# A change to a kernel

A Trainium2 kernel in raw Bass. Each change is traced through the code before it is run; then its result is given, and at the end why.

## The inputs

The reference program's inputs, by name, type and shape:

~~~text
x: float32 [2, 2048, 512]
cond_512: float32 [2, 256]
itok_BxS_0_999: int32 [2, 2048]
itok_BxS_0_4: int32 [2, 2048]
cond_64: float32 [2, 64]
fside_Bx32_0: float32 [2, 32]
mask_BxS_ik0: int32 [2, 2048]
L0_cond_weight: float32 [512, 512]
L0_cond_bias: float32 [512]
L0_cond_affine_w: float32 [512, 256]
L0_cond_affine_b: float32 [512]
L0_attn_alpha: float32 [1, 1, 512]
L0_attn_fc_w: float32 [512, 512]
L0_attn_fc_b: float32 [512]
L0_attn_fc_r_w: float32 [512, 512]
L0_attn_fc_r_b: float32 [512]
L0_attn_fc_i_w: float32 [512, 512]
L0_attn_fc_i_b: float32 [512]
L0_attn_fc_gate_w: float32 [512, 512]
L0_attn_fc_gate_b: float32 [512]
L0_attn_norm_w: float32 [512]
L0_attn_norm2_w: float32 [512]
L0_attn_mlp_gate_w: float32 [1536, 512]
L0_attn_mlp_gate_b: float32 [1536]
L0_attn_mlp_fc_w: float32 [1536, 512]
L0_attn_mlp_fc_b: float32 [1536]
L0_attn_out_w: float32 [512, 1536]
L0_attn_out_b: float32 [512]
L0_cond2_pw_g: float32 [500, 512]
L0_cond2_pw_b: float32 [500, 512]
L0_cond2_cp_g: float32 [5, 512]
L0_cond2_cp_b: float32 [5, 512]
L0_cond2_tm_g: float32 [5, 512]
L0_cond2_tm_b: float32 [5, 512]
L0_cond2_ms_g: float32 [3, 512]
L0_cond2_ms_b: float32 [3, 512]
L0_cond2_mem_W1: float32 [256, 512]
L0_cond2_mem_b1: float32 [512]
L0_cond2_mem_W2: float32 [512, 512]
L0_cond2_mem_b2: float32 [512]
L0_cond2_mem_g: float32 [512]
L0_cond2_mem_be: float32 [512]
L0_cond2_noi_W1: float32 [64, 512]
L0_cond2_noi_b1: float32 [512]
L0_cond2_noi_W2: float32 [512, 512]
L0_cond2_noi_b2: float32 [512]
L0_cond2_noi_g: float32 [512]
L0_cond2_noi_be: float32 [512]
L0_cond2_res_W1: float32 [32, 512]
L0_cond2_res_b1: float32 [512]
L0_cond2_res_W2: float32 [512, 512]
L0_cond2_res_b2: float32 [512]
L0_cond2_res_g: float32 [512]
L0_cond2_res_be: float32 [512]
L0_cond2_int_W1: float32 [3072, 512]
L0_cond2_int_b1: float32 [512]
L0_cond2_int_W2: float32 [512, 512]
L0_cond2_int_b2: float32 [512]
L0_cond2_int_g: float32 [512]
L0_cond2_int_be: float32 [512]
L0_cond2_aw: float32 [6]
L0_ffn_rhs: float32 [512, 512]
~~~

## The kernel

This version passes the check below. Parts that the changes do not touch are left out, as marked.

~~~python
import concourse.bass as bass
from concourse import mybir
from contextlib import ExitStack
F32 = mybir.dt.float32
F32R = mybir.dt.float32r
BF16 = mybir.dt.bfloat16
I32 = mybir.dt.int32
ALU = mybir.AluOpType
ACT = mybir.ActivationFunctionType
AX = mybir.AxisListType
RMAX = bass.bass_isa.ReduceOp.max
P = 128
D = 512
KT = D // P
BATCH, SEQ = 2, 2048
TOK = BATCH * SEQ
BT = 512
NB = TOK // BT
BPB = SEQ // BT
TT = BT // P
# ... lines 21 to 23 left out
NCP, NMS = 5, 3
# ... lines 25 to 36 left out
    _at += _w
NVEC = _at
PASSES = [(0, 0), (0, 1), (1, 0)]
KB = 1024
O2, Z0, G1, F1, O1, F2, G2, XT_AT, O0 = (KB * n for n in (120, 162, 32, 48, 64, 80, 96, 112, 16))
HR_AT, HF_AT, Z1, PR_AT, RSTD_AT, F0, G0, GG_AT, PF_AT, SMALL_AT = (KB * n for n in (0, 136, 144, 152, 160, 170, 186, 202, 204, 206))
HALF = 8 * KB
A_AT = tuple(KB * n for n in (104, 120, 128, 96, 152, 80, 88))
B_AT = tuple(KB * n for n in (162, 170, 178, 186, 194, 136, 144))
PAIR_AT, OUT_AT, COPY_AT = 0, 112 * KB, 64 * KB
WB_AT, RAW_AT, SUM_AT = (16 * KB, 48 * KB), (32 * KB, 36 * KB), (40 * KB, 44 * KB)
GELU_AT = tuple(KB * n for n in (30, 62, 76, 78))
ROOT_AT, FIRST_ROOT_AT = (160 * KB, 202 * KB), (160 * KB, 94 * KB)
LATE_AT = (96 * KB, 98 * KB)
# ... lines 51 to 74 left out
    return OB * (n // FT) + (OB if n % FT == FT - 1 else n % FT + 1)
def adaln_attn_ffn_kernel(nc, ins, out):
    xT = ins["xT"].rearrange("(k p) t -> p k t", p=P)
    out_v = out.rearrange("b s c -> (b s) c").rearrange("(n p) c -> p n c", p=P)
    hs2_d = nc.dram_tensor("hs2_d", (D, TOK), F32, kind="Internal").ap().rearrange("(k p) t -> p k t", p=P)
    p_d = nc.dram_tensor("p_d", (F, TOK), F32, kind="Internal").ap().rearrange("(j p) t -> p j t", p=P)
    x1_d = nc.dram_tensor("x1_d", (TOK, D), F32, kind="Internal").ap().rearrange("(n p) c -> p n c", p=P)
    x1T_d = nc.dram_tensor("x1T_d", (D, TOK), F32, kind="Internal").ap().rearrange("(k p) t -> p k t", p=P)
    ctx = ExitStack()
    with ctx:
        ps = [ctx.enter_context(nc.psum_tensor(f"bank{i}", [P, 512], F32)) for i in range(8)]
        vec = ctx.enter_context(nc.sbuf_tensor("vec_sb", [P, NVEC], F32))
        ident = ctx.enter_context(nc.sbuf_tensor("ident_sb", [P, P], F32))
        ones_r = ctx.enter_context(nc.sbuf_tensor("ones_mean", [P, P], F32R))
        eps6 = ctx.enter_context(nc.sbuf_tensor("eps6", [P, 8], F32))[:, 0:1]
        def v(name, k=None):
            a, w = VEC[name]
            return vec[:, a:a + w] if k is None else vec[:, a + k:a + k + 1]
        base = nc.sbuf_base
        def at(name, shape, where, dt=F32):
            return nc.alloc_sbuf_tensor_at(name, shape, dt, offset=base + where)
        def following(sems, marks):
            return mlp_half(nc, at, sems, marks, ps, vec, v, ident, ones_r, eps6, ins, xT, hs2_d, x1_d, x1T_d, p_d, out_v)
        with nc.Block() as block:
            attention_half(nc, at, block, following, ps, vec, v, ident, ones_r, eps6, ins, xT, hs2_d)
def two_ahead(eng, first, body):
    first()
    body(0, 0, True, True)
    with eng.Fori(0, NB // 2 - 2) as i:
        body(2 * i + 1, 1, True, True)
# ... lines 105 to 117 left out
def tile_of(tokens, n):
    return tokens[:, bass.ds(n, 1), :].rearrange("p n c -> p (n c)")
def attention_half(nc, at, block, following, ps, vec, v, ident, ones_r, eps6, ins, xT, hs2_d):
    sems = []
    mem = ExitStack()
    with mem:
        def sb(name, shape, dt=F32):
            return mem.enter_context(nc.sbuf_tensor(name, shape, dt))
        def sem(name):
            sems.append(nc.alloc_semaphore(name))
            return sems[-1]
        with nc.sbuf_tensor("attn_stage", [P, 5, 2, KT, D], F32) as stage:
# ... lines 130 to 189 left out
        C, HS, R, I = ps[0:2], ps[2:4], ps[4:6], ps[6:8]
# ... lines 191 to 194 left out
        mlp = following(sems, {"projected": y_ps, "h_high": h_high, "h_low": h_low, "hs": hs_ps, "r": r_ps, "i": i_ps,
# ... lines 196 to 198 left out
        def _(sp):
            def load(b):
                if not (isinstance(b, int) and b == 0):
                    sp.wait_ge(x_low, KT * b)
                sp.dma_start(xin[:], xT[:, :, bass.ts(b, BT)]).then_inc(x_loaded, 16)
            early_block, early, run = mlp["sync"](sp)
            def body(b, q, nxt, nxt2):
# ... lines 206 to 212 left out
                sp.dma_start(hs2_d[:, :, bass.ts(b, BT)], u[:]).then_inc(hs2_stored, 16)
            def load_weights(n):
                sp.dma_start(raw[:, n], ins[names[n]].rearrange("(k p) o -> p k o", p=P)).then_inc(w_loaded[n], 16)
            def prepare():
                sp.dma_start(vec[:], ins["vec"]).then_inc(s_vec, 16)
                sp.dma_start(condT, ins["condT"]).then_inc(s_cond, 16)
                sp.dma_start(aff, ins["affT"].rearrange("(k p) o -> p k o", p=P)).then_inc(s_aff, 16)
# ... lines 220 to 226 left out
                sp.dma_start(ident[:], ins["ident"]).then_inc(s_ident, 16)
# ... lines 228 to 231 left out
        def _(pe):
            early, run = mlp["tensor"](pe)
# ... lines 234 to 271 left out
            def mean_square_early(b, dst):
                pe.wait_ge(sq_add, 3 * (b + 1))
                pe.matmul(dst[:], ones_r[:].bitcast(F32), hf[:, 0, :], start=True, stop=True).then_inc(ms_ps, 1)
            def mean_square(b, q):
                pe.wait_ge(sq_high, b - 1)
                pe.wait_ge(sq_low, b - 1)
                pe.matmul(C[0][:], ones_r[:], hr[:, q, 0, 0, :], start=True, stop=False)
                pe.matmul(C[0][:], ones_r[:], hr[:, q, 1, 0, :], start=False, stop=True).then_inc(ms_ps, 1)
# ... lines 280 to 368 left out
        def _(act):
# ... lines 370 to 389 left out
            def sum_high(b, q):
                act.wait_ge(g_ps, KT * (b - 1))
                act.wait_ge(sq_add, 3 * (b + 1))
                act.activation(hr[:, q, 0, 0, :], hf[:, 0, :], ACT.Copy).then_inc(sq_high, 1)
            def root(b):
                act.wait_ge(ms_ps, b + 1)
                act.wait_ge(h_full, KT * b)
                act.activation(rstd[:], C[0][:], ACT.Sqrt, bias=eps6).then_inc(rms, 1)
            def h_parts(b, q):
                if not (isinstance(b, int) and b < 2):
                    act.wait_ge(g_ps, KT * (b - 1))
                for k in range(KT):
                    act.wait_ge(h_full, KT * b + k + 1)
                    act.activation(hr[:, q, 0, k, :], hf[:, k, :], ACT.Copy).then_inc(h_high, 1)
# ... lines 404 to 469 left out
            def split_high(n, ks=range(KT)):
                act.wait_ge(w_loaded[n], 16)
                for k in ks:
                    act.activation(parts[n][:, 0, k], raw[:, n, k], ACT.Copy, scale=w_scale(n, k)).then_inc(w_high, 1)
            def x_early(b):
                act.wait_ge(x_loaded, 16 * (b + 1))
                act.wait_ge(s_sty, BATCH)
                for k in range(KT):
                    act.activation(XP[b][:, 0, k, :], xin[:, k, :], ACT.Copy, scale=sty[:, k, 0:1]).then_inc(x_high, 1)
# ... lines 479 to 485 left out
            def prepare():
                act.dma_start(raw[:, 0], ins[names[0]].rearrange("(k p) o -> p k o", p=P)).then_inc(w_loaded[0], 16)
# ... lines 488 to 507 left out
                act.activation(rstd[:], MS0[:], ACT.Sqrt, bias=eps6).then_inc(rms, 1)
# ... lines 509 to 516 left out
        def _(pool):
            early, run = mlp["gpsimd"](pool)
# ... lines 519 to 540 left out
        def _(dve):
            early, run = mlp["vector"](dve)
# ... lines 543 to 658 left out
            def prepare():
# ... lines 660 to 666 left out
                dve.memset(eps6, 1e-6)
                dve.memset(tr[:], 1.0 / D)
                link(dve.memset(keep[:], 1.0))
                link(dve.tensor_copy(ones_r[:], tr[:, 0:P]))
# ... lines 671 to 712 left out
                normalise(0, 0)
                h_low_parts(0, 0)
                split_low(3)
                clip(1, 1, [1])
                split_low(4)
            two_ahead(dve, prepare, body)
            run()
def mlp_half(nc, at, sems, att, ps, vec, v, ident, ones_r, eps6, ins, xT, hs2_d, x1_d, x1T_d, p_d, out_v):
    spent = list(sems)
    def sem(name):
        return nc.alloc_semaphore(name)
    def early_sem(name):
        spent.append(sem(name))
        return spent[-1]
    hop = [[at(f"h2_parts{p}_{o}", [P, 2, 2, BT], where, F32R) for o, where in enumerate(region)]
           for p, region in enumerate((A_AT, B_AT))]
    tsum = [{o: at(f"h2_sum{p}_{o}", [P, 2, BT], region[T4] if o == T2 else region[o] + 4 * KB) for o in (T1, T2, T3, T4)}
            for p, region in enumerate((A_AT, B_AT))]
    sq = [[at(f"h2_squares{p}_{n}", [P, KT, BT], region[T3 + n]) for n in range(2)] for p, region in enumerate((A_AT, B_AT))]
    su = [[at(f"square_sum_parts{p}_{n}", [P, 2, BT], region[T3 + n] + 2 * KB, F32R) for n in range(2)]
# ... lines 733 to 738 left out
    cp = [[at(f"product_copy{s}_{n}", [P, BT], COPY_AT + 2 * KB * (3 * s + n)) for n in range(3)] for s in range(2)]
    gl = [at(f"gelu2_{n}", [P, BT], GELU_AT[n]) for n in range(4)]
    po = [at(f"product_out{n}", [P, BT], OUT_AT + 2 * KB * n) for n in range(4)]
    weights = [ins["mlp_gate_g"], ins["mlp_fc_g"]]
    names = ["mlp_gate_b", "mlp_fc_b"]
    X, Y, Z = (ps[0], ps[4]), (ps[1], ps[5]), (ps[2], ps[3])
    MS = [(ps[0], ps[1])] + [(ps[6], ps[7])] * 3
# ... lines 746 to 758 left out
    ow = [at(f"mlp_out_w{n}", [P, 2, KT, D], where, F32R) for n, where in enumerate((G2, F2, O2))]
    oraw = [at(f"raw_out{n}", [P, KT, D], where + HALF) for n, where in enumerate((G2, F2, O2))]
    PT_AT = [HR_AT + 2 * KB * n for n in range(4)] + [GG_AT, PF_AT]
    NPT = len(PT_AT)
    pt = [at(f"p_tile{n}", [P, BT], where) for n, where in enumerate(PT_AT)]
    NPR = 4
    pr = [at(f"p_parts{n}", [P, 2, BT], where, F32R)
          for n, where in enumerate((HR_AT + 8 * KB, HR_AT + 12 * KB, PR_AT, PR_AT + 4 * KB))]
    zt = [at("hs2_even", [P, KT, BT], O1), at("hs2_odd", [P, KT, BT], Z1)]
    xt = at("x_columns", [P, KT, BT], XT_AT)
    rows_of = [at("x1_rows", [P, TT, D], HF_AT)] * (NB - 2) + [at("x1_rows_late", [P, TT, D], G2)]
    o_loaded = [sem(f"mlp_out_w_loaded{n}") for n in range(3)]
    o_hi, o_lo = sem("mlp_out_w_high"), sem("mlp_out_w_low")
    p_loaded = [sem(f"p_loaded{n}") for n in range(NPT)]
    p_high, p_low, o_ps = sem("p_high"), sem("p_low"), sem("mlp_out_ps")
    t_ps, t_evac, t_stored = sem("x1_tok_ps"), sem("x1_tok_evac"), sem("x1_tok_stored")
    x_loaded, x_stored = sem("xt_loaded"), sem("x1_stored")
    zt_loaded = (sem("hs2_again0"), sem("hs2_again1"))
    r1, r2 = sem("mlp_added"), sem("hs2_added")
    ACC = [ps[0:4], ps[4:8]]
    TOK_PE = {2: 0, 3: 1, 4: 2, 5: 3}
    TOK_ACT = {5: 0, 6: 1, 7: 2, 8: 3}
    R2_AT = {9: (0, 1), 10: (2, 3)}
    ADD_AT = 2
    HEAD = 3
    OUT_W = (NG - 7, NG - 5, NG - 3)
    def hook_bank(j):
        return (ps[6:8] if j < 8 else ps[2:4])[(j + 1) % 2]
    def hooks_at(b, j, late):
        s = FT * (b - LAST_FIRST) + j
        return [n for n in range(FT) if (min(HOOK[n] + 2, 3 * FT - 1) if late else HOOK[n]) == s]
    last_of = {"out": o_ps, "tokens": t_ps, "tok_evac": t_evac, "tok_stored": t_stored, "x1": r1, "hs2": r2,
# ... lines 791 to 796 left out
    ffn = conditioned_ffn(nc, at, cleared, ps, vec, v, ident, ones_r, ins, x1_d, x1T_d, xt, out_v)
# ... lines 798 to 807 left out
    def sync_program(sp):
        last_small, last_w1, last_c_rows, last_w2, last_slots, last_late_slots, last_early, last_run = ffn["sync"](sp, last_of)
        def load_pair(u):
            for n in range(2):
                sp.dma_start(z[:, n], hs2_d[:, :, bass.ts(2 * u + n, BT)]).then_inc(z_loaded[n], 16)
        def load_raw(k, n):
            sp.dma_start(raw[k][:], weights[k][CHUNK[n]]).then_inc(raw_loaded[k], 16)
        def store(visit, n):
            quad, pair, chunk = VISITS[visit]
            m, half_of = TILES[n]
            sp.dma_start(p_d[:, 2 * chunk + m, bass.ts(4 * quad + 2 * pair + half_of, BT)], po[n][:])\
              .then_inc(po_stored[n], 16)
        def early_block():
            sp.wait_ge(att["projected"], KT * NB)
            sp.wait_ge(att["stored"], 16 * 2)
            load_pair(0)
        def early():
            sp.wait_ge(att["r"], KT * NB)
# ... lines 826 to 834 left out
        def next_pair(u):
            sp.wait_ge(hop_lo, NO * (u - 1) + READY[B22])
            sp.wait_ge(t_sum, 4 * u)
            sp.wait_ge(att["stored"], 16 * 2 * (u + 1))
            load_pair(u)
        def visit(i):
# ... lines 841 to 852 left out
            if i == FIRST[3] // 2 + 1:
                sp.wait_ge(p_ps[4], FIRST[3])
                for c in range(3):
                    sp.dma_start(oraw[c][:], ins["out_wT"].rearrange("(k p) o -> p k o", p=P)[:, c * KT:(c + 1) * KT])\
                      .then_inc(o_loaded[c], 16)
            for t in range(3):
                sp.wait_ge(p_mul, 3 * i + t + 1)
                store(i, t)
        def load_hs2(b):
            sp.dma_start(zt[b % 2][:], hs2_d[:, :, bass.ts(b, BT)]).then_inc(zt_loaded[b % 2], 16)
        def body(b):
            if b == 0:
                sp.wait_ge(p_end, NV)
                store(NV - 1, 3)
                sp.wait_ge(p_ps[4], NG)
# ... lines 868 to 875 left out
                last_small()
            if b == NB - 2:
                last_slots()
            if b:
                sp.wait_ge(r1, KT * b)
                sp.dma_start(x1T_d[:, :, bass.ts(b - 1, BT)], xt[:]).then_inc(x_stored, 16)
                sp.wait_ge(x_stored, 16 * b)
                sp.wait_ge(t_ps, TT * b)
            sp.dma_start(xt[:], xT[:, :, bass.ts(b, BT)]).then_inc(x_loaded, 16)
            if b == LAST_FIRST:
                last_w1()
                last_w2()
                last_c_rows()
            if b:
                sp.wait_ge(t_evac, TT * b)
                sp.dma_start(x1_d[:, bass.ds(TT * (b - 1), TT), :], rows_of[b - 1][:]).then_inc(t_stored, 16)
            if b == NB - 2:
                last_late_slots()
            if b == NB - 1:
                last_early()
# ... lines 896 to 902 left out
    def tensor_program(pe):
        last_early, ready, last_run = ffn["tensor"](pe, last_of, hook_bank)
        def mean_square(u, n):
            pe.wait_ge(su_lo, 2 * u + n + 1)
            if u == 1:
                pe.wait_ge(att["gelu"], KT * NB)
            elif u > 1:
                pe.wait_ge(rms, 2 * u - 1 + n)
            pe.matmul(MS[u][n][:], ones_r[:], su[u % 2][n][:, 0, :], start=True, stop=False)
            pe.matmul(MS[u][n][:], ones_r[:], su[u % 2][n][:, 1, :], start=False, stop=True).then_inc(ms_ps, 1)
# ... lines 913 to 926 left out
        def group(g):
# ... lines 928 to 930 left out
            if g == 0:
                pe.wait_ge(rms, 2)
                pe.wait_ge(att["u"], KT * NB)
            elif g == 1:
                pe.wait_ge(att["gelu"], KT * (NB - 1) + 1)
# ... lines 936 to 941 left out
            if g == 1:
                pe.wait_ge(att["gelu"], KT * (NB - 1) + 2)
# ... lines 944 to 960 left out
        def project_out(b, j):
# ... lines 962 to 966 left out
            for c in range(KT):
                if j == 0:
                    if b == 0:
                        pe.wait_ge((gelu, c12, c11, c11)[c], (4 * NV, NG - 1, NG - 1, NG)[c])
                    elif b == 1:
                        pe.wait_ge((p_end, c12, rms, rms)[c], (NV, NG, 2 * 4, 2 * 4)[c])
                    else:
                        pe.wait_ge(r1, KT * (b - 2) + c + 1)
                        pe.wait_ge(t_evac, TT * (b - 1))
                    if b == NB - 1 and c == 2:
                        ready(7)
                        ready(8)
                for m, (s, w) in enumerate(PASSES):
                    i = pe.matmul(ACC[b % 2][c][:], ow[j // KT][:, s, j % KT, c * P:(c + 1) * P], pr[n % NPR][:, w, :],
                                  start=j == 0 and m == 0, stop=j == FT - 1 and m == 2)
                if j == FT - 1 or c == KT - 1:
                    i.then_inc(o_ps, 1)
        def to_tokens(b, t):
            pe.wait_ge(r1, KT * (b + 1))
            if t >= 2:
                pe.wait_ge(t_evac, TT * b + t - 1)
            for k in range(KT):
                i = pe.transpose(ACC[b % 2][t % 2][:, k * P:(k + 1) * P], xt[:, k, t * P:(t + 1) * P], ident[:])
            i.then_inc(t_ps, 1)
        def body(b):
            for j in range(FT):
                project_out(b, j)
                if b == 0 and j == 0:
                    last_product(NG - 1)
                if b and j in TOK_PE:
                    to_tokens(b - 1, TOK_PE[j])
                for n in hooks_at(b, j, False):
                    if n >= 4:
                        ready(n - 1)
                        pe.wait_ge(r1, KT * b)
                        last_early(n)
# ... lines 1003 to 1012 left out
    def scalar_program(act):
        last_early, last_run = ffn["scalar"](act, last_of, hook_bank)
        def squares(u, n):
            act.wait_ge(z_loaded[n], 16 * (u + 1))
            if u == 1:
                act.wait_ge(att["gates"], KT * NB)
# ... lines 1019 to 1022 left out
        def sum_high(u, n):
            act.wait_ge(sq_add, 3 * (2 * u + n + 1))
            act.activation(su[u % 2][n][:, 0, :], sq[u % 2][n][:, 0, :], ACT.Copy).then_inc(su_hi, 1)
        def root(u, n):
            act.wait_ge(ms_ps, 2 * u + n + 1)
            act.wait_ge(h_full, KT * max(2 * u + n - 1, 0))
            act.activation(rstd[u][n][:], MS[u][n][:], ACT.Sqrt, bias=eps6).then_inc(rms, 1)
        def operand_high(u, o):
# ... lines 1031 to 1038 left out
            if u == 0 and o == B11:
                act.wait_ge(att["added"], KT * (NB - 1))
            elif u == 1 and o == B11:
                act.wait_ge(att["stored"], 16 * NB)
            if o == T4:
                act.wait_ge(hop_lo, NO * u + READY[T2])
            act.activation(hop[p][o][:, 0], src, ACT.Copy).then_inc(hop_hi, 1)
        def weights_high(k, n):
# ... lines 1047 to 1049 left out
            else:
                act.wait_ge(att[("hs", "i")[k]], KT * NB)
            act.activation(wb[k][:, 0, A11:S1], raw[k][:, A11:S1], ACT.Copy).then_inc(w_hi[k], 1)
        def weight_sums_high(k, n):
            act.wait_ge(w_sum[k], 4 * (n + 1))
            act.activation(wb[k][:, 0, S1:NM], ws[k][:], ACT.Copy).then_inc(w_hi[k], 1)
        def load_tile(n):
# ... lines 1057 to 1067 left out
            act.dma_start(pt[n % NPT][:], p_d[:, j, bass.ts(b, BT)]).then_inc(p_loaded[n % NPT], 16)
        def tile_high(n):
# ... lines 1070 to 1072 left out
            act.activation(pr[n % NPR][:, 0, :], pt[n % NPT][:], ACT.Copy).then_inc(p_high, 1)
            if n and n + NPT - 1 < NT:
                load_tile(n + NPT - 1)
        def out_weights_high(n):
            act.wait_ge(o_loaded[n], 16)
            act.activation(ow[n][:, 0], oraw[n][:], ACT.Copy).then_inc(o_hi, 1)
# ... lines 1079 to 1132 left out
        def group(g):
# ... lines 1134 to 1143 left out
                copy_6(g)
                for what in w_preps(g):
                    weight_sums_high(*what)
            beside(g)
            if k == 0:
                gelu_of(g, 0)
                gelu_of(g, 1)
        def evacuate_rows(b, t):
            act.wait_ge(t_ps, TT * b + t + 1)
            act.wait_ge(t_stored, 16 * b)
            if b == NB - 2:
                act.wait_ge(o_ps, o_after(FT * (NB - 1) + KT - 1))
            act.activation(rows_of[b][:, t, :], ACC[b % 2][t % 2][:], ACT.Copy).then_inc(t_evac, 1)
        def body(b):
            for j in range(FT):
                n = FT * b + j
                if n >= HEAD:
                    tile_high(n)
                if b and j in TOK_ACT:
                    evacuate_rows(b - 1, TOK_ACT[j])
                for h in hooks_at(b, j, True):
                    last_early(h)
        def early(m):
            if m == -1:
                squares(0, 0)
            elif m == -2:
# ... lines 1170 to 1241 left out
    def vector_program(dve):
# ... lines 1243 to 1265 left out
        def operand_sums(u, part):
            t = tsum[u % 2]
            if part == 0:
                dve.wait_ge(h_full, 2 * KT * (u + 1))
                if u == 1:
                    dve.wait_ge(att["stored"], 16 * NB)
# ... lines 1272 to 1341 left out
        def sum_out(g, t):
# ... lines 1343 to 1348 left out
            elif i == 0:
                dve.wait_ge(att["added"], KT * NB)
# ... lines 1351 to 1436 left out
def conditioned_ffn(nc, at, cleared, ps, vec, v, ident, ones_r, ins, x1_d, x1T_d, xt, out_v):
    def sem(name):
        return nc.alloc_semaphore(name)
# ... lines 1440 to 1500 left out
    c_rows = [at(f"cond_rows{n}", [P, D], O0 + 2 * KB * n) for n in range(3)]
    hid_rows = at("cond_hidden_rows", [P, D], O0 + 6 * KB)
    part_rows = at("cond_part_rows", [P, D], O0 + 8 * KB)
    cv = at("cond_vec", [P, D], O0 + 6 * KB)
    hid = at("cond_hidden", [P, 3, KT, GROUP], O0 + 12 * KB)
    b_col = at("bias_columns", [P, 3, KT, GROUP], O0 + 12 * KB + 1536)
    b16 = at("bias16", [P, 3, KT, NOH], O0 + 15 * KB)
    c_col = at("cond_columns", [P, 3, KT, GROUP], O0 + 10 * KB)
# ... lines 1509 to 1513 left out
    t_hi = at("bias_high", [P, D], F2 + 12 * KB, F32R)
    zero_t = at("zero_row", [P, D], F2 + 14 * KB)
# ... lines 1516 to 1520 left out
    A, ring = ps[4:8], [ps[1], ps[3], ps[0], ps[2]]
# ... lines 1522 to 1550 left out
    setup, SETUP = sem("p_setup"), {"states": 1, "half": 2, "sum": 3, "ident": 4, "tripled": 5, "row": 6}
# ... lines 1552 to 1560 left out
    FRONT = {"h": "th", "t": "tt", "s": "ts"}
# ... lines 1562 to 1594 left out
    def number(kind, t):
        return (kind + "_ps", TT if kind in ("qt", "ff") else KT, t)
    END_QT, END_FF = ring[0:2], ring[2:4]
    LAST_ROWS = TT * (NB - 1)
    FREED = {2: 1, 3: 2, 6: 3, 7: 4}
    def item_no(kind, k):
        return next(n for n, it in enumerate(items) if it[0:2] == (kind, k))
    def bank(kind, k):
        return next(bank_of[n] for n, it in enumerate(items) if it[0] == kind and it[1] == k)
    def x_columns(b, k):
        return xs_first[:, k - 2] if isinstance(b, int) and b == 0 and k >= 2 else xs[:, k % 2]
    def sync_program(sp, mlp):
        def load(b):
            sp.dma_start(x1t[:], x1_d[:, bass.ds(TT * b, TT), :]).then_inc(S["x1_loaded"], 16)
        def load_ids(b):
            sp.dma_start(ids[0:2 * NCP, :], ins["id5"][:, bass.ts(b, BT)].partition_broadcast(2 * NCP))\
              .then_inc(S["ids_loaded"], 16)
            sp.dma_start(ids[2 * NCP:NOH, :], ins["id3"][:, bass.ts(b, BT)].partition_broadcast(2 * NMS))\
              .then_inc(S["ids_loaded"], 16)
            sp.dma_start(ids[NOH:NR, :], ins["batch_id"][:, bass.ts(b, BT)].partition_broadcast(2 * BATCH))\
              .then_inc(S["ids_loaded"], 16)
        def tail(b, nxt2):
            def residual(t):
                if t >= 2:
                    sp.wait_ge(S["added"], TT * (b - 1) + t - 1)
                sp.dma_start(xres[:, t % 2], tile_of(x1_d, TT * (b - 1) + t)).then_inc(res_loaded[t % 2], 16)
# ... lines 1621 to 1625 left out
            for t in range(TT):
                sp.wait_ge(S["added"], TT * (b - 1) + t + 1)
                sp.dma_start(tile_of(out_v, TT * (b - 1) + t), ut[:, t]).then_inc(stored[t], 16)
                if t + 2 < TT:
                    residual(t + 2)
        def last(b):
            for t in range(TT):
                sp.wait_ge(S["end_made"], 2 + t + 1)
                sp.dma_start(tile_of(out_v, TT * (b - 1) + t), ut[:, t]).then_inc(stored[t], 16)
# ... lines 1635 to 1643 left out
        def early_small():
            sp.wait_ge(cleared, 1)
            for name, dst in (("aw", aw[:]), ("rowid", rowid[:]), ("id_pw", id_all[:]), ("id_time", id_row[:]),
                              ("id_scale", id_ms[:])):
                sp.dma_start(dst, ins[name]).then_inc(ld["small"], 16)
            sp.wait_ge(setup, SETUP["states"])
            sp.dma_start(sT[:, :, 0:BATCH], ins["states"].rearrange("p (k b) -> p k b", b=BATCH))\
              .then_inc(ld["mw1"], 16)
            sp.wait_ge(mlp["tok_stored"], 16)
            load(0)
        def early_w1():
            for i in range(3):
                sp.dma_start(mw1[:, W1_ROW[i]:W1_ROW[i] + W1_K[i]],
                             ins[f"W1_{i}"].rearrange("(k p) o -> p k o", p=P)).then_inc(ld["mw1"], 16)
        def early_c_rows():
            sp.dma_start(b16[:], ins["b16"]).then_inc(ld["c_rows"], 16)
            for n in range(3):
                sp.dma_start(c_rows[n][0:3 * BATCH], ins["cond_rows"][:, n]).then_inc(ld["c_rows"], 16)
        def early_w2():
            for i in range(3):
                sp.dma_start(mw2[i][:], ins[f"W2_{i}"].rearrange("(k p) o -> p k o", p=P)).then_inc(ld["mw2"], 16)
# ... lines 1665 to 1671 left out
        def early():
            sp.wait_ge(mlp["hs2"], KT * NB)
            for k in range(2, KT):
                sp.dma_start(xs_first[:, k - 2], x1T_d[:, k, bass.ts(0, BT)]).then_inc(first_loaded, 16)
            sp.wait_ge(tb_ps, 1)
            for k in range(2):
                sp.dma_start(xs[:, k], x1T_d[:, k, bass.ts(0, BT)]).then_inc(xs_loaded[k], 16)
# ... lines 1679 to 1682 left out
        def load_slot(j):
            sp.dma_start(raw[j][:], ins["int_W1"][j * D:(j + 1) * D].rearrange("(k p) o -> p k o", p=P))\
              .then_inc(ld[f"slot{j}"], 16)
        def prepare():
            sp.wait_ge(ts_rows, 16 * TT)
            sp.wait_ge(tab_done, 1)
            sp.dma_start(rraw[:], ins["rhs"].rearrange("(k p) o -> p k o", p=P)).then_inc(ld["rhs"], 16)
            sp.wait_ge(mlp["out"], OB * NB)
            sp.dma_start(w2raw[:], ins["int_W2"].rearrange("(k p) o -> p k o", p=P)).then_inc(ld["w2"], 16)
            sp.wait_ge(mlp["x1"], KT * NB)
            sp.dma_start(x1T_d[:, :, bass.ts(NB - 1, BT)], xt[:]).then_inc(mlp["stored"], 16)
            sp.wait_ge(S["op_low"], XF)
            sp.dma_start(rows[:].rearrange("p r d -> p (r d)"), ins["rows"]).then_inc(ld["rows"], 16)
            sp.wait_ge(mlp["tok_evac"], TT * NB)
            sp.dma_start(x1_d[:, TT * (NB - 1):TT * NB, :], last_rows[:]).then_inc(mlp["tok_stored"], 16)
            sp.wait_ge(mlp["tok_stored"], 16 * NB)
            sp.wait_ge(mlp["stored"], 16 * NB)
        def run():
            two_ahead(sp, prepare, body)
            last(NB)
            for t in range(TT):
                sp.wait_ge(stored[t], 16 * NB)
        return early_small, early_w1, early_c_rows, early_w2, early_slots, late_slots, early, run
    def tensor_program(pe, mlp, bank_at):
        def wait_bank(b, n, prev):
            m = n - len(ring)
            if m < 0:
                if not (isinstance(b, int) and b == 0):
                    pe.wait_ge(S["z_low"], KT * b)
                elif n in FREED:
                    pe.wait_ge(mlp["tok_evac"], LAST_ROWS + FREED[n])
# ... lines 1714 to 1721 left out
            if not prev and n in FREED:
                pe.wait_ge(mlp["tok_evac"], LAST_ROWS + FREED[n])
            name, per, i, o = items[m][2]
            pe.wait_ge(S[name], per * (b + o) + i + 1)
        def last_tokens(ts):
            pe.wait_ge(mlp["x1"], KT * NB)
            for t in ts:
                for k in range(KT):
                    i = pe.transpose(ring[2 + t % 2][:, k * P:(k + 1) * P], xt[:, k, t * P:(t + 1) * P], ident[:])
                i.then_inc(mlp["tokens"], 1)
        def item(b, q, n, prev):
            kind, k, (_, _, _, off) = items[n]
            if not prev and n == 0:
                pe.wait_ge(mlp["tok_evac"], LAST_ROWS)
# ... lines 1736 to 1742 left out
        def emit(b, q, n, dst=None):
            kind, k, _ = items[n]
            dst = dst if dst else bank_of[n]
            if kind in ("th", "tt", "ts"):
                pe.wait_ge(S[{"th": "h_prod", "tt": "t_prod", "ts": "s_prod"}[kind]], TT * (b + 1))
                for t in range(TT):
                    src = {"th": hn[:, t], "tt": gts[t][:, 0], "ts": gts[t][:, 1]}[kind]
                    i = pe.transpose(dst[:, t * P:(t + 1) * P], src[:, k * P:(k + 1) * P], ident[:])
            elif kind == "qt":
# ... lines 1752 to 1755 left out
            elif kind == "ff":
# ... lines 1757 to 1759 left out
            i.then_inc(S[number(kind, k)[0]], 1)
        def peak_item(n, src, ready, count):
            wait_bank(0, n, False)
            pe.wait_ge(ready, count)
            for c in range(KT):
                i = pe.transpose(bank_of[n][:, c * P:(c + 1) * P], src[:, c * P:(c + 1) * P], ident[:])
            i.then_inc(peak_ps, 1)
        def main(b, s):
# ... lines 1768 to 1775 left out
            for m in range(KT):
                if s == 0 and isinstance(b, int) and b == 0:
                    pe.wait_ge(mlp["x1"], TT * (NB - 1) + m + 1)
# ... lines 1779 to 1808 left out
        def second(b, turns, ending=False):
            if isinstance(b, int) and b == 0:
                pe.wait_ge(w2_lo, KT)
            for t, ks in turns:
                for k in ks:
# ... lines 1814 to 1816 left out
                    if k == 0:
                        pe.wait_ge(S["z_full"], KT * b + t + 1)
                        if ending:
                            pe.wait_ge(S["end_made"], 2)
                            pe.matmul(A[t][:], ones_r[:], b2r[:], start=True, stop=False)
# ... lines 1822 to 1872 left out
        def early(j):
# ... lines 1874 to 1883 left out
            elif j == 5:
                pe.wait_ge(hrow, 1)
                for k in range(KT):
                    x = pe.transpose(bank[:, k * P:k * P + 3 * GROUP], hid_rows[0:3 * GROUP, k * P:(k + 1) * P],
                                     ident[0:3 * GROUP, 0:3 * GROUP])
# ... lines 1889 to 1901 left out
            elif j == 8:
                pe.wait_ge(c_chain, 6)
                for k in range(KT):
                    x = pe.transpose(bank[:, 6 * k:6 * k + 6], cv[0:3 * BATCH, k * P:(k + 1) * P],
                                     ident[0:3 * BATCH, 0:3 * BATCH])
# ... lines 1907 to 1940 left out
        def prepare():
            pe.wait_ge(mlp["out"], OB * NB)
# ... lines 1943 to 1945 left out
    def scalar_program(act, mlp, bank_at):
        def load_x(b, k):
# ... lines 1948 to 1951 left out
            act.dma_start(xs[:, k % 2], x1T_d[:, k, bass.ts(b, BT)]).then_inc(xs_loaded[k % 2], 16)
        def x_high(b, k):
# ... lines 1954 to 1960 left out
            act.activation(op[:, k, 0, :], x_columns(b, k), ACT.Copy).then_inc(S["op_high"], 1)
        def front_high(b, s):
            o, k = steps[s]
            kind = FRONT[o]
            act.wait_ge(S[kind + "_ps"], KT * b + k + 1)
            act.wait_ge(S["z_ps"], (NS - 1) * b + s - 3)
            act.activation(op[:, s % 4, 0, :], bank(kind, k)[:], ACT.Copy).then_inc(S["op_high"], 1)
        def last_rows_out(ts):
            for t in ts:
                act.wait_ge(mlp["tokens"], LAST_ROWS + t + 1)
                act.activation(last_rows[:, t, :], ring[2 + t % 2][:], ACT.Copy).then_inc(mlp["tok_evac"], 1)
        def centre(which, b, t, src, dst, pre, done):
            act.wait_ge(S[pre + "_rs"], 2 * (b + 1))
            act.activation(dst, src, ACT.Identity, scale=rstd[:, which, t:t + 1],
                           bias=shift[:, which, t:t + 1]).then_inc(S[done], 1)
        def x_centre(b, ts=range(TT)):
            act.wait_ge(S["t_prod"], TT * b)
# ... lines 1978 to 1986 left out
        def q_mul(b, t):
            act.wait_ge(S["inv_done"], TT * b + t + 1)
            act.activation(ut[:, t, :], ut[:, t, :], ACT.Copy, scale=sc[:, 2, t:t + 1],
                           bias=MAGIC).then_inc(S["q_mul"], 1)
        def q_cast(b, t):
# ... lines 1992 to 1994 left out
            act.activation(qb[:, t % 2, :], ut[:, t, :], ACT.Copy, bias=-MAGIC).then_inc(S["q_cast"], 1)
        def q_evac(b, t, src=None):
# ... lines 1997 to 2000 left out
            act.activation(qT[:, t % 2].rearrange("p k t -> p (k t)"), src[:].bitcast(BF16)[:, 0:BT],
                           ACT.Copy).then_inc(S["qt_evac"], 1)
# ... lines 2003 to 2007 left out
        def rhs_add_magic(ks):
            for k in ks:
                act.wait_ge(rhs_mul, k + 1)
                act.activation(rraw[:, k, :], rraw[:, k, :], ACT.Copy, bias=MAGIC).then_inc(rhs_add, 1)
        def rhs_round(ks):
            act.wait_ge(mlp["stored"], 16 * NB)
            for k in ks:
                act.wait_ge(rhs_clipped, k + 1)
                act.activation(rq[:, k, :], rraw[:, k, :], ACT.Copy, bias=-MAGIC).then_inc(rhs_q, 1)
        def hidden(b):
            if isinstance(b, int) and b == 0:
                act.wait_ge(tab_done, 1)
                act.wait_ge(mlp["tok_stored"], 16 * NB)
            for m in range(KT):
# ... lines 2022 to 2026 left out
                act.activation(zr[:, 0, m, :], tf[:, m % 2, :], ACT.Copy).then_inc(S["z_high"], 1)
        def body(b, q, prev, nxt):
            for s in range(NS):
# ... lines 2030 to 2049 left out
                if not prev and s == W2_AT:
                    act.wait_ge(ld["w2"], 16)
                    act.activation(w2[:, 0], w2raw[:], ACT.Copy).then_inc(w2_hi, 1)
                if not prev and s == PEAK_AT + 1:
                    act.wait_ge(peak_ps, 1)
                    for n in range(2):
                        act.wait_ge(rhs_scale, n + 1)
                        act.activation(am[:, 1 - n, :].rearrange("p (c j) -> p c j", c=KT),
                                       peak[:, n + 1].unsqueeze(2).broadcast_to([P, KT, P]), ACT.Copy).then_inc(peak_wide, 1)
                if not prev and s == PEAK_AT + 3:
                    act.wait_ge(peak_ps, 2)
                    act.activation(rsc[:], bank("qt", 2)[:], ACT.Copy).then_inc(peak_read, 1)
                if not prev and s == PEAK_AT + 4:
                    act.wait_ge(peak_ps, 3)
                    act.activation(am[:, 1, :], bank("qt", 3)[:], ACT.Copy).then_inc(peak_read, 1)
# ... lines 2065 to 2106 left out
        def split_high(i):
            slot, n = SLOT[i]
            act.wait_ge(ld[f"slot{slot}"], 16)
            act.activation(w1[n][:, 0], raw[slot][:], ACT.Copy, scale=wm[:, slot:slot + 1]).then_inc(w_hi, 1)
        def early(j):
# ... lines 2112 to 2116 left out
            elif j == 4:
                act.wait_ge(hid_ps, 1)
                act.activation(hid_rows[0:3 * GROUP, :], bank[0:3 * GROUP, :], ACT.Copy).then_inc(hrow, 1)
# ... lines 2120 to 2124 left out
            elif j == 6:
                act.wait_ge(vec_ps, 1)
                act.activation(part_rows[:], bank[:], ACT.Copy).then_inc(vrow, 1)
# ... lines 2128 to 2130 left out
            elif j == 9:
                act.wait_ge(mlp["hs2"], KT * (NB - 1))
                x_centre(0)
                act.wait_ge(cst_ps, 1)
                act.activation(hid_rows[:], bank[:], ACT.Copy).then_inc(brow, 1)
            elif j == 10:
                split_high(1)
                act.wait_ge(tb_ps, 1)
                act.activation(part_rows[:], bank[:], ACT.Copy).then_inc(brow, 1)
            elif j == 11:
                act.wait_ge(mlp["out"], OB * (NB - 1) + KT)
                act.wait_ge(mlp["tok_stored"], 16 * (NB - 1))
                act.wait_ge(brow_ps, 1)
                act.activation(hid_rows[0:GROUP], bank[0:GROUP, :], ACT.Copy).then_inc(brow, 1)
                for k in range(KT):
                    act.wait_ge(wx_done, 2 + k + 1)
                    act.activation(w1[0][:, 0, k], wx[:, k], ACT.Copy).then_inc(wx_hi, 1)
                    if k < 2:
                        x_high(0, k)
        def prepare():
            act.wait_ge(brow, 3)
            act.activation(t_hi[0:NR], hid_rows[0:NR, :], ACT.Copy).then_inc(brow, 1)
# ... lines 2153 to 2159 left out
    def gpsimd_program(pool, mlp):
        FENCES = TT + 3
        def gather(b, t):
# ... lines 2163 to 2168 left out
            pool.indirect_dma_start(gb[:, t % 2, :], None, ins["pw_gb"][:],
# ... lines 2170 to 2210 left out
        def tokens(b, prev):
# ... lines 2212 to 2248 left out
        def prepare():
            pool.wait_ge(setup, SETUP["half"])
            pool.wait_ge(mlp["tok_stored"], 16 * (NB - 2))
# ... lines 2252 to 2259 left out
            pool.wait_ge(mlp["out"], OB * NB)
# ... lines 2261 to 2284 left out
    def vector_program(dve, mlp, bank_at):
# ... lines 2286 to 2457 left out
        def early(j):
            r6 = slice(0, 3 * BATCH)
            c_b2, c_g, c_be = (r[r6] for r in c_rows)
            if j == 0:
# ... lines 2462 to 2466 left out
                dve.tensor_copy(identb[:], ident[:]).then_inc(setup, 1)
            elif j == 1:
# ... lines 2469 to 2473 left out
                dve.wait_ge(setup, SETUP["row"])
# ... lines 2475 to 2640 left out
def lay_out(inputs):
# ... lines 2642 to 2679 left out
    row = np.concatenate([np.arange(n) for n in (NCP, NCP, NMS, NMS, BATCH, BATCH)])
# ... lines 2681 to 2691 left out
def kernel(**inputs):
# ... lines 2693 to 2697 left out
    ins = {n: nc.dram_tensor(n, a.shape, mybir.dt.from_np(a.dtype), kind="ExternalInput").ap()
# ... lines 2699 to 2703 left out
~~~

## The check

Each version is built for the chip and then run in the instruction-level simulator with its race detector on. The run must end, and the outputs must be finite and agree with the reference within bounds. A version can fail by a data race, a semaphore race, a deadlock, NaN or inf, wrong values, a read of memory that it has not written, or a refusal by the build. The simulator fills memory that was never written with NaN and refuses most reads of bytes that still belong to an earlier tile.

## Change 1, to the kernel above

~~~diff
--- before.py
+++ after.py
@@ -1702,6 +1702,15 @@
             last(NB)
             for t in range(TT):
                 sp.wait_ge(stored[t], 16 * NB)
+            U16 = mybir.dt.uint16
+            toy_d = nc.dram_tensor("toy_d", (D, 1024), U16, kind="Internal").ap()
+            toy_s = at("toy_s", [P, D], 144 * KB, U16)
+            toy_f = at("toy_f", [P, KT, BT], 145 * KB)
+            toy = sem("toy")
+            sp.dma_start(toy_d.rearrange("(k p) t -> p k t", p=P), toy_f[:].bitcast(U16).rearrange("p k (t c) -> p k t c", c=1)[:, :, :, 0]).then_inc(toy, 16)
+            sp.wait_ge(toy, 16)
+            sp.dma_start(toy_s[:], toy_d[:, 0:P], transpose=True).then_inc(toy, 16)
+            sp.wait_ge(toy, 32)
         return early_small, early_w1, early_c_rows, early_w2, early_slots, late_slots, early, run
     def tensor_program(pe, mlp, bank_at):
         def wait_bank(b, n, prev):
~~~

### Trace

1. The single hunk appends to `run()` in the last stage's `sync_program`, after the `stored[t]` waits. It adds DRAM tensor `toy_d` (512 x 1024 uint16), `toy_s` at 144 KB ([128, 512] uint16), `toy_f` at 145 KB ([128, 4, 512] fp32) and semaphore `toy`. A DMA copies `toy_f` to `toy_d`, and a transposing DMA goes from `toy_d[:, 0:P]` to `toy_s`. No PSUM bank, loop or other engine's program is edited.

2. Names. `at(name, shape, where, dt=F32)` reaches `conditioned_ffn` as a parameter and `sem` is its local helper, so both resolve in the nested `run`. `U16` is assigned before use, `toy_d` ends in `.ap()`, and KT, BT, D and P are module constants. The printed names `toy_*` are not used elsewhere.

3. Shapes of the first copy. `toy_f` has 4 x 512 fp32 words, which bitcast to [128, 4, 1024] uint16. Splitting t with c=1 gives [128, 4, 1024, 1], and index 0 removes the unit axis, leaving [128, 4, 1024] with step 1. The destination, 512 = 4 x 128 rows of 1024, becomes [128, 4, 1024]. The shapes match, the partition is dim 0 alone, and no cast occurs because both sides are uint16.

4. Could the descriptor count overflow? The outer dim is 128 on both sides, so k = 16. Contiguous runs of 1024 give 128 x 4 = 512 runs, or 32 per engine. Even one descriptor per element would be 524288 / 16 = 32768, plus one for the semaphore. The Trainium skill's page on DMA puts the HWDGE limit at 65,535 per engine, so this closes under either reading.

5. Transpose legality. The source slice is [512, 128] and the destination [128, 512], its exact transpose. The dtype has 2 bytes, the destination is SBUF, the queue is SP, and 128 and 512 are both multiples of 16. The DMA page in the Trainium skill also asks for 32-byte alignment. The offset 144 KB is a multiple of 32, leaving `base`, which depends on `vec` of NVEC x 4 bytes and three further tensors. `ident` and `ones_r` take 512 bytes each and `eps6` 32 bytes. The widths that NVEC sums are in omitted lines, so the alignment is not proved here.

6. Extent. `toy_s` takes 1024 bytes, 144 to 145 KB. `toy_f` takes 8192 bytes, 145 to 153 KB. The two do not overlap, and both end far below existing buffers such as `SMALL_AT` at 206 KB, so space is not an issue.

7. Are the bytes of `toy_f` written? `hs2_odd` is at `Z1` = 144 KB with 8 KB, filled by `load_hs2` for odd b; that covers 144 to 152 KB. `p_parts2` begins at `PR_AT` = 152 KB, and `tile_high` writes its high half, 2 KB from 152 KB. With NPR = 4 and many tiles, n % 4 = 2 occurs. So 145 to 153 KB has been written long before. Reinterpreting stale fp32 bits as uint16 cannot form a NaN, and nothing reads `toy_s`.

8. Could a late writer race with the read, or a late reader with the transpose's write? The existing `last(NB)` waits `S["end_made"]` up to 2 + t + 1 for each t and stores, and `run` then waits `stored[t]` to 16 * NB. The final rows come from the end of the chain of second-layer products, and those follow the first-layer products and their operands. An engine still touching 144 to 153 KB would have to do work not feeding the last rows. Earlier users `hs2_odd` and `p_parts` precede `mlp["x1"]` at KT * NB, awaited in `prepare`. The last stage's own buffers in this range are in omitted lines, so this part rests on the output dependence.

9. Order between the two DMAs. The skill says one queue does not order a read after an earlier write. Here `sp.wait_ge(toy, 16)` stands between them, and a single DMA of increment 16 is in flight, so the count means all data landed. The second raises it to 32 and `sp.wait_ge(toy, 32)` follows. No other increment touches `toy`, and it starts fresh, so neither a semaphore race nor a hang appears.

10. Is another crossbar stream active? The printed DMAs on SP and ACT carry no `transpose=True`; the transposes elsewhere are `pe.transpose`. The remote-write hazard also needs traffic that the printed code does not issue.

11. Weighing. Outputs are already stored and `toy_d` is internal, so wrong values are unlikely. The riskiest access is the transpose's write at 144 KB over earlier buffers, closed by `sp.wait_ge(stored[t], 16 * NB)` behind the `end_made` chain. Residual doubt lies in the alignment of `base` and in unseen late users of that range. The forecast is that the version should pass.

Verdict before the run: it passes the check (chance of passing: 73 in 100).

### Result

The version read memory that it had not written, or went out of bounds.

~~~text
RuntimeError: Attempt to read data for sbuf tensor toy_f_944 (id: 194) accessed memory that's potentially conflicting with
  - time_scale_rows0_137 (line 95, 
~~~

## Trying a fix

The message, which is cut after "line 95, ", says that a read through toy_f_944 (id 194) met bytes that still belong to time_scale_rows0_137. The line `toy_f = at("toy_f", [P, KT, BT], 145 * KB)` gives a new name to 145 to 153 KB, and nothing writes through that name before the first added copy reads it. Step 7 showed only that the bytes had once been written, under other names; `time_scale_rows0` is likely a last-stage buffer from a left-out line. A repair has to give the copy a source written under its own name. `ut` serves: `last` already stores its four tiles after the `end_made` waits, and it needs no further write over old buffers, unlike a load into `toy_f`. `toy_s` is only written and `toy_d` is written before its read, so neither repeats the slip.

~~~diff
--- before.py
+++ after.py
@@ -1706,5 +1706,5 @@
             toy_d = nc.dram_tensor("toy_d", (D, 1024), U16, kind="Internal").ap()
             toy_s = at("toy_s", [P, D], 144 * KB, U16)
-            toy_f = at("toy_f", [P, KT, BT], 145 * KB)
+            toy_f = ut
             toy = sem("toy")
             sp.dma_start(toy_d.rearrange("(k p) t -> p k t", p=P), toy_f[:].bitcast(U16).rearrange("p k (t c) -> p k t c", c=1)[:, :, :, 0]).then_inc(toy, 16)
~~~

The copy now reads the four finished tiles of `ut`, which SP has already read after `end_made`, so ownership and order should hold. TT equals KT and D equals BT, so the view stays [128, 4, 1024], provided `ut` is laid out as its printed uses suggest. The transpose's write to `toy_s` at 144 KB was not reached in the failed run; its alignment and its order after the last readers of those bytes remain the main risk, the latter likely closed by the output chain. Chance of passing: 82 in 100.

The patched version passed the check.

The pass confirms that the source of the first copy was the fault and that the shape of `ut`, whose allocation is in left-out lines, fits the view; the patched version was not run on a chip. The patch cures the fault, because the DMA now reads data written through the tensor that it reads, and it adds no wait. The writes of the finished rows of `ut` are in left-out lines, so the try rested on them. It gives up `toy_f` as a separate buffer at 145 KB. The write of `toy_s` at 144 KB raised no objection. That `time_scale_rows0` is a last-stage buffer stayed a guess at left-out lines, and the message does not show that it reaches the bytes of `toy_s`.

## Why change 1 failed

The rule comes from the check's text: most reads of bytes that still belong to an earlier tensor are refused. A new tensor over reused addresses therefore needs a write of its own before most reads, this DMA's among them. Before the change the final stores of SP read `ut`, which holds the finished rows once the `end_made` waits have passed. The waits on `stored[t]` come before the read of `toy_f` but supply no data, the added waits on `toy` come after it, and no other placement would have given `toy_f` a writer.

On a chip the DMA would move stale bytes into `toy_d`, an internal tensor that only the second toy DMA reads. Its result `toy_s` goes unread, and the outputs are already stored. For this read only the checker objects.

The trace in hindsight. Step 7 went wrong. It asks "Are the bytes of `toy_f` written?" and counts writes under other names as the answer. Searching the printed lines for a write to `toy_f` finds none: it appears in its `at(...)` line and as one DMA source. The remark on NaN answers a different question, and the step's list of owners was not complete.

Step 8 treated the range as a matter of order alone. Step 11 named the write of `toy_s` as the riskiest access when it was the read of `toy_f`; the patched version keeps that write and passes.

The forecast in step 11 that the version should pass was also wrong. A new buffer whose name appears once at its placement and once as a source is a source without data, and that could be seen by reading alone.

To carry over. When a change places a new SBUF name over reused addresses and reads it, find the write made through that same tensor, whatever Python name it goes by, before the first read; for most reads, earlier writes by overlapping tensors, and waits that order the read, do not satisfy this checker.
